# Output-projection bias in the second routing stage moved from the vector engine into the PSUM accumulation

A Trainium2 kernel in raw Bass, reviewed for correctness before it was run.

## The reference

~~~python
import numpy as np
import jax
import jax.numpy as jnp
def _softmax(x, axis=-1):
    return jax.nn.softmax(x, axis=axis)
def _gelu(x):
    return jax.nn.gelu(x, approximate=True)
def _silu(x):
    return jax.nn.silu(x)
def _sigmoid(x):
    return jax.nn.sigmoid(x)
def _layernorm(x, axis=-1, eps=1e-05):
    m = jnp.mean(x, axis=axis, keepdims=True)
    v = jnp.var(x, axis=axis, keepdims=True)
    return (x - m) / jnp.sqrt(v + eps)
def _scatter_add(tgt, idx, src, axis=0):
    return tgt.at[idx].add(src)
def _segment_sum(src, seg, n):
    return jax.ops.segment_sum(src, seg, n)
kernel_name = 'mk_macaron_d1_jaxref_r2_6da5e8'
def setup_inputs(seed: int=0):
    np.random.seed(seed)
    _w = jnp.asarray
    def _L0_attn_setup():
        import jax, jax.numpy as jnp
        import numpy as np
        D_MODEL = 512
        NHEAD = 16
        HEAD_DIM = D_MODEL // NHEAD
        MAX_POS = 1024
        def _rope_tables(seq_len, dim):
            inv_freq = 1.0 / 10000.0 ** (jnp.arange(0, dim, 2, dtype=jnp.float32) / dim)
            t = jnp.arange(seq_len, dtype=jnp.float32)[:, None]
            freqs = t * inv_freq[None, :]
            emb = jnp.concatenate([freqs, freqs], axis=-1)
            return (jnp.cos(emb), jnp.sin(emb))
        def _rotate_half(x):
            x1, x2 = jnp.split(x, 2, axis=-1)
            return jnp.concatenate([-x2, x1], axis=-1)
        def _apply_rope(x, cos, sin):
            c = cos[None, :, None, :]
            s = sin[None, :, None, :]
            return x * c + _rotate_half(x) * s
        key = jax.random.key(seed)
        ks = jax.random.split(key, 9)
        B, L, D = (4, 1024, D_MODEL)
        lim = 1.0 / np.sqrt(D)
        def lin(k):
            kw, kb = jax.random.split(k)
            W = jax.random.uniform(kw, (D, D), jnp.float32, -lim, lim)
            b = jax.random.uniform(kb, (D,), jnp.float32, -lim, lim)
            return (W, b)
        Wq, bq = lin(ks[0])
        Wk, bk = lin(ks[1])
        Wv, bv = lin(ks[2])
        Wo, bo = lin(ks[3])
        x = jax.random.normal(ks[4], (B, L, D), jnp.float32)
        return {'x': x, 'Wq': Wq, 'bq': bq, 'Wk': Wk, 'bk': bk, 'Wv': Wv, 'bv': bv, 'Wo': Wo, 'bo': bo}
    _L0_attn_in = _L0_attn_setup()
    def _L0_ffn_setup():
        import math
        import jax, jax.numpy as jnp
        import numpy as np
        CAPACITY_FACTOR = 1.25
        key = jax.random.key(seed)
        ks = jax.random.split(key, 5)
        B, S, H, F, E = (4, 2048, 512, 512, 32)
        scale_in = 1.0 / math.sqrt(H)
        scale_mid = 1.0 / math.sqrt(F)
        return {'x': jax.random.normal(ks[0], (B, S, H), dtype=jnp.float32), 'w_router': jax.random.normal(ks[1], (H, E), dtype=jnp.float32) * scale_in, 'w_gate': jax.random.normal(ks[2], (E, H, F), dtype=jnp.float32) * scale_in, 'w_up': jax.random.normal(ks[3], (E, H, F), dtype=jnp.float32) * scale_in, 'w_down': jax.random.normal(ks[4], (E, F, H), dtype=jnp.float32) * scale_mid}
    _L0_ffn_in = _L0_ffn_setup()
    _d = {'L0_attn_x': _L0_attn_in['x'], 'L0_attn_Wq': _L0_attn_in['Wq'], 'L0_attn_bq': _L0_attn_in['bq'], 'L0_attn_Wk': _L0_attn_in['Wk'], 'L0_attn_bk': _L0_attn_in['bk'], 'L0_attn_Wv': _L0_attn_in['Wv'], 'L0_attn_bv': _L0_attn_in['bv'], 'L0_attn_Wo': _L0_attn_in['Wo'], 'L0_attn_bo': _L0_attn_in['bo'], 'L0_ffn_w_router': _L0_ffn_in['w_router'], 'L0_ffn_w_gate': _L0_ffn_in['w_gate'], 'L0_ffn_w_up': _L0_ffn_in['w_up'], 'L0_ffn_w_down': _L0_ffn_in['w_down']}
    _x0 = _d['L0_attn_x']
    _d['L0_attn_x'] = jax.random.normal(jax.random.fold_in(jax.random.key(seed), 1), (8, 1024, 512), dtype=_x0.dtype)
    del _x0
    return _d
def reference(L0_attn_x, L0_attn_Wq, L0_attn_bq, L0_attn_Wk, L0_attn_bk, L0_attn_Wv, L0_attn_bv, L0_attn_Wo, L0_attn_bo, L0_ffn_w_router, L0_ffn_w_gate, L0_ffn_w_up, L0_ffn_w_down):
    def _L0_attn_ref(x, Wq, bq, Wk, bk, Wv, bv, Wo, bo):
        import jax, jax.numpy as jnp
        import numpy as np
        D_MODEL = 512
        NHEAD = 16
        HEAD_DIM = D_MODEL // NHEAD
        MAX_POS = 1024
        def _rope_tables(seq_len, dim):
            inv_freq = 1.0 / 10000.0 ** (jnp.arange(0, dim, 2, dtype=jnp.float32) / dim)
            t = jnp.arange(seq_len, dtype=jnp.float32)[:, None]
            freqs = t * inv_freq[None, :]
            emb = jnp.concatenate([freqs, freqs], axis=-1)
            return (jnp.cos(emb), jnp.sin(emb))
        def _rotate_half(x):
            x1, x2 = jnp.split(x, 2, axis=-1)
            return jnp.concatenate([-x2, x1], axis=-1)
        def _apply_rope(x, cos, sin):
            c = cos[None, :, None, :]
            s = sin[None, :, None, :]
            return x * c + _rotate_half(x) * s
        B, L, D = x.shape
        H, hd = (NHEAD, HEAD_DIM)
        q = (x @ Wq.T + bq).reshape(B, L, H, hd)
        k = (x @ Wk.T + bk).reshape(B, L, H, hd)
        v = (x @ Wv.T + bv).reshape(B, L, H, hd)
        cos, sin = _rope_tables(L, hd)
        q = _apply_rope(q, cos, sin)
        k = _apply_rope(k, cos, sin)
        scores = jnp.einsum('bqhd,bkhd->bhqk', q, k) / np.sqrt(hd).astype(np.float32)
        attn = jax.nn.softmax(scores, axis=-1)
        out = jnp.einsum('bhqk,bkhd->bqhd', attn, v).reshape(B, L, D)
        return out @ Wo.T + bo
    def _L0_ffn_ref(x, w_router, w_gate, w_up, w_down):
        import math
        import jax, jax.numpy as jnp
        import numpy as np
        CAPACITY_FACTOR = 1.25
        B, S, H = x.shape
        E = w_gate.shape[0]
        T = B * S
        C = int(math.ceil(CAPACITY_FACTOR * T / E))
        xt = x.reshape(T, H)
        logits = xt @ w_router
        probs = jax.nn.softmax(logits, axis=-1)
        top1 = jnp.argmax(probs, axis=-1)
        gate = jnp.take_along_axis(probs, top1[:, None], axis=1)[:, 0]
        onehot = jax.nn.one_hot(top1, E, dtype=jnp.int32)
        pos = jnp.cumsum(onehot, axis=0)[jnp.arange(T), top1] - 1
        accepted = pos < C
        slot = jnp.where(accepted, top1 * C + pos, E * C)
        buf = jnp.zeros((E * C + 1, H), dtype=x.dtype).at[slot].set(xt)
        buf = buf[:E * C].reshape(E, C, H)
        g = jnp.einsum('ech,ehf->ecf', buf, w_gate)
        u = jnp.einsum('ech,ehf->ecf', buf, w_up)
        y = jnp.einsum('ecf,efh->ech', jax.nn.silu(g) * u, w_down)
        out_tok = y.reshape(E * C, H)[jnp.clip(slot, 0, E * C - 1)]
        out_tok = jnp.where(accepted[:, None], out_tok * gate[:, None], 0.0)
        return (xt + out_tok).reshape(B, S, H)
    x = L0_attn_x
    x = x + 0.5 * _L0_ffn_ref(_layernorm(x, axis=-1), L0_ffn_w_router, L0_ffn_w_gate, L0_ffn_w_up, L0_ffn_w_down)
    x = x + _L0_attn_ref(_layernorm(x, axis=-1), L0_attn_Wq, L0_attn_bq, L0_attn_Wk, L0_attn_bk, L0_attn_Wv, L0_attn_bv, L0_attn_Wo, L0_attn_bo)
    x = x + 0.5 * _L0_ffn_ref(_layernorm(x, axis=-1), L0_ffn_w_router, L0_ffn_w_gate, L0_ffn_w_up, L0_ffn_w_down)
    return x
_drawn_inputs = setup_inputs
def setup_inputs(seed=0):
    import zlib
    import numpy as np
    out = dict(_drawn_inputs(seed))
    spreads = {}
    factors = {'L0_attn_Wq': 8.0,
     'L0_attn_bq': 8.0,
     'L0_attn_Wk': 8.0,
     'L0_attn_bk': 8.0,
     'L0_attn_Wv': 7.144,
     'L0_attn_bv': 5.339,
     'L0_attn_Wo': 4.475,
     'L0_attn_bo': 20.748}
    for name, (base, spread) in spreads.items():
        noise = np.random.default_rng([zlib.crc32(name.encode()), seed]).standard_normal(out[name].shape)
        drawn = base * np.exp(spread * noise) if base else spread * noise
        out[name] = jnp.asarray(drawn.astype(out[name].dtype))
    for name, factor in factors.items():
        out[name] = (out[name] * factor).astype(out[name].dtype)
    return out
~~~

## The kernel before

This version passed the check below.

Parts that the change does not touch are left out, as marked.

~~~python
import concourse.bass as bass
from concourse import mybir
from contextlib import ExitStack
F32 = mybir.dt.float32
F32R = mybir.dt.float32r
BF16 = mybir.dt.bfloat16
I32 = mybir.dt.int32
U32 = mybir.dt.uint32
ALU = mybir.AluOpType
ACT = mybir.ActivationFunctionType
AX = mybir.AxisListType
P = 128
B, L, D = 8, 1024, 512
T = B * L
NH, HD = 16, 32
E, F = 32, 512
C = (5 * T + 4 * E - 1) // (4 * E)
CP = C
NOSLOT = E * CP
META = 4
KD = D // P
KF = F // P
TJ = 4
GROUP = TJ * P
NG = T // GROUP
EPS = 1e-5
BANK = 512
# ... lines 28 to 45 left out
def rounds_ahead(eng, n, body):
    def pair(i, more=True):
        body(i, 0, (i, 1), (i + 1, 0) if more else None)
        body(i, 1, (i + 1, 0) if more else None, (i + 1, 1) if more else None)
# ... lines 50 to 87 left out
class Space:
    def __init__(self, nc, name):
        self.nc, self.name, self.ctx, self.sems = nc, name, ExitStack(), []
    def sb(self, name, shape, dt=F32):
        return self.ctx.enter_context(self.nc.sbuf_tensor(f"{self.name}_{name}", shape, dt))
    def ps(self, name, shape, dt=F32):
        return self.ctx.enter_context(self.nc.psum_tensor(f"{self.name}_{name}", shape, dt))
    def bank(self, name, n):
        return self.ps(name, [P, BANK])[:, 0:n]
    def sem(self, name):
        self.sems.append(self.ctx.enter_context(self.nc.semaphore(f"{self.name}_{name}")))
# ... lines 99 to 118 left out
def route(nc, name, moved, x_in, wr, cst, base_out, table, attn=None):
    S = Space(nc, name)
    sb, ps, sem = S.sb, S.ps, S.sem
    NX = 4
    NA = 3
    with S.ctx:
# ... lines 125 to 169 left out
        s_x = [sem(f"s_xin{b}") for b in range(NX)]
        s_stats = sem("s_stats")
        s_mv = sem("s_mv")
        s_std = sem("s_std")
        s_rstd = sem("s_rstd")
        s_xn = sem("s_xn")
        s_stdh = sem("s_stdh")
        s_hold = sem("s_hold")
        s_lin = sem("s_lin")
        s_base = sem("s_base")
        s_base_stored = S.pair(sem, "s_base_stored")
        s_tp = sem("s_tp")
        s_xnT = sem("s_xnT")
        s_logits = sem("s_logits")
        s_top = sem("s_top")
        s_shifted = sem("s_shifted")
        s_exp = sem("s_exp")
        s_onehot = sem("s_onehot")
        s_pos = sem("s_pos")
        s_slots = sem("s_slots")
        s_run = sem("s_run")
        s_scat = moved
        pick = Chain(sem("s_pick"), 4)
        place = Chain(sem("s_place"), 9)
        n_const = 5
        if attn:
            ao_in, woT, bo = attn
            bo_sb = sb("bo", [P, D])
            wraw = sb("wraw", [P, KD, D])
            wo = S.pair(sb, "wo", [P, KD, D], F32R)
            ao = [S.pair(sb, f"ao{b}", [P, KD, GROUP], F32R) for b in range(NA)]
            op = [ps(f"op{j}", [P, D]) for j in range(TJ)]
            s_wraw = sem("s_wraw")
            s_bo = sem("s_bo")
            s_ao = [sem(f"s_ao{b}") for b in range(NA)]
            s_wo = sem("s_wo")
            s_xb = sem("s_xb")
            s_op = sem("s_op")
            s_x2 = sem("s_x2")
        block = S.block()
        def x_ap(ap, r):
            return tiles(ap[r * GROUP:(r + 1) * GROUP, :])
        def ao_ap(part, r):
            return ao_in[part, r // 2:r // 2 + 1, :, r % 2 * GROUP:(r % 2 + 1) * GROUP].rearrange(
                "o (k p) q -> p (o k) q", p=P)
        @block.sync
        def _(sp):
            def load(r):
                sp.wait_ge(s_xn, past(TJ * (r - NX + 1)))
                sp.wait_ge(s_base, past(TJ * (r - NX + 1)))
                sp.dma_start(x[r % NX][:, :, :], x_ap(x_in, r)).then_inc(s_x[r % NX], 16)
            def load_ao(r):
                sp.wait_ge(s_op, past(TJ * (r - NA + 1)))
                for part in range(2):
                    sp.dma_start(ao[r % NA][part][:, :, :].bitcast(F32), ao_ap(part, r)).then_inc(s_ao[r % NA], 16)
            def store_base(r):
                sp.wait_ge(s_base, TJ * (r + 1))
                sp.dma_start(x_ap(base_out, r), base[r % 2][:, :, :]).then_inc(s_base_stored[r % 2], 16)
            if attn:
                sp.dma_start(wraw[:, :, :], woT.rearrange("(k p) n -> p k n", p=P)).then_inc(s_wraw, 16)
                load_ao(0)
            load(0)
            if attn:
                sp.dma_start(bo_sb[:, :], bo.rearrange("(o n) -> o n", o=1).broadcast_to([P, D])).then_inc(s_bo, 16)
            sp.dma_start(ident[:, :], cst["ident"]).then_inc(s_const, 16)
            sp.dma_start(wr_sb[:, :, :], wr.rearrange("(k p) e -> p k e", p=P)).then_inc(s_const, 16)
            if attn:
                load_ao(1)
            load(1)
            sp.dma_start(trif[:, :], cst["tri"]).then_inc(s_const, 16)
            sp.dma_start(iota[:, :], cst["iota"]).then_inc(s_const, 16)
            sp.dma_start(tokf[:, :], cst["tok"]).then_inc(s_const, 16)
            sp.wait_ge(s_memset, 5)
            sp.dma_start(table[0:NOSLOT, :].rearrange("(p n) o -> p (n o)", p=P),
                         unset[:, :, :].rearrange("p n o -> p (n o)")).then_inc(s_unset, 16)
            for r in range(2, NX):
                if attn and r < NA:
                    load_ao(r)
                load(r)
            for r in range(NG):
                store_base(r)
                if attn and r + NA < NG:
                    load_ao(r + NA)
                if r + NX < NG:
                    load(r + NX)
            for par in range(2):
                sp.wait_ge(s_base_stored[par], 16 * (NG // 2))
            sp.wait_ge(s_const, 16 * n_const)
            sp.wait_ge(s_unset, 16)
        @block.gpsimd
        def _(pool):
            nc.gpsimd.memset(ones[:, :], 1.0).then_inc(s_memset, 1)
            nc.gpsimd.memset(unset[:, :, 0:1], T).then_inc(s_memset, 1)
            nc.gpsimd.memset(unset[:, :, 1:META], 0).then_inc(s_memset, 1)
            nc.gpsimd.memset(eps[:, :], EPS).then_inc(s_memset, 1)
            nc.gpsimd.memset(run[:, :], 0.0).then_inc(s_memset, 1)
            pool.wait_ge(s_unset, 16)
            for r in range(NG):
                par = r % 2
                pool.wait_ge(s_slots, r + 1)
                for j in range(TJ):
                    nc.gpsimd.indirect_dma_start(
                        out=table[0:NOSLOT, :], out_offset=bass.IndirectOffsetOnAxis(ap=slot_i[par][:, j:j + 1], axis=0),
                        in_=pay[par][:, j, :], in_offset=None,
                        bounds_check=NOSLOT - 1, oob_is_err=False).then_inc(s_scat[par], 16)
            for par in range(2):
                pool.wait_ge(s_scat[par], 16 * TJ * (NG // 2))
        @block.scalar
        def _(act):
            act.wait_ge(s_memset, 5)
            def norm(r):
                act.wait_ge(s_mv, TJ * (r + 1))
                nc.scalar.activation(std[:, :], mv[:, :, 1], ACT.Sqrt, bias=eps[:, 0:1]).then_inc(s_std, 1)
            def copies(r, js):
                for j in js:
                    n = TJ * r + j
                    act.wait_ge(s_tp, n + 1)
                    act.wait_ge(s_logits, past(n - 1))
                    nc.scalar.activation(xnT[j % 2][:, :, :], tp[j % 2][:, :, :], ACT.Copy).then_inc(s_xnT, 1)
# ... lines 289 to 297 left out
                                         bias=shift[r % 2][:, j:j + 1],
                                         scale=grow[r % 2][:, j:j + 1]).then_inc(s_base, 1)
            norm(0)
            norm(1)
            copies(0, range(TJ))
            bases(0, range(TJ))
            for r in range(NG):
                exps(r)
                if r + 1 < NG:
                    copies(r + 1, (0, 1))
                    bases(r + 1, (0, 1))
                if r + 2 < NG and not attn:
                    norm(r + 2)
                if r + 1 < NG:
                    copies(r + 1, (2, 3))
                    bases(r + 1, (2, 3))
                if r + 2 < NG and attn:
                    norm(r + 2)
        @block.vector
        def _(dve):
            dve.wait_ge(s_memset, 5)
            if attn:
                dve.wait_ge(s_wraw, 16)
                nc.vector.tensor_copy(wo[0][:, :, :], wraw[:, :, :]).then_inc(s_wo, 1)
                dve.wait_ge(s_wo, 1)
                nc.vector.tensor_tensor(out=wo[1][:, :, :], in0=wraw[:, :, :], in1=wo[0][:, :, :].bitcast(F32),
                                        op=ALU.subtract).then_inc(s_wo, 1)
                dve.wait_ge(s_bo, 16)
            def bias(r):
                dve.wait_ge(s_x[r % NX], 16 * (r // NX + 1))
                nc.vector.tensor_tensor(out=x[r % NX][:, :, :], in0=x[r % NX][:, :, :],
                                        in1=bo_sb[:, :].unsqueeze(1).broadcast_to([P, TJ, D]),
                                        op=ALU.add).then_inc(s_xb, 1)
            def measure(r, js):
                b = r % NX
                dve.wait_ge(s_x[b], 16 * (r // NX + 1))
                if attn:
                    dve.wait_ge(s_xb, r + 1)
                for j in js:
                    n = TJ * r + j
                    if attn:
                        dve.wait_ge(s_op, n + 1)
                        nc.vector.tensor_tensor(out=x[b][:, j, :], in0=x[b][:, j, :], in1=op[j][:, :],
                                                op=ALU.add).then_inc(s_x2, 1)
                        dve.wait_ge(s_x2, n + 1)
                    dve.wait_ge(s_mv, past(n - 1))
                    nc.vector.bn_stats(stats[j % 2][:, :], x[b][:, j, :]).then_inc(s_stats, 1)
                    dve.wait_ge(s_stats, n + 1)
                    dve.wait_ge(s_std, r)
                    dve.wait_ge(s_xn, TJ * r)
                    nc.vector.bn_aggr(mv[:, j, :], stats[j % 2][:, :]).then_inc(s_mv, 1)
            def normalise(r):
                par = r % 2
                dve.wait_ge(s_std, r + 1)
                dve.wait_ge(s_mv, TJ * (r + 1))
                nc.vector.reciprocal(rstd[:, :], std[:, :]).then_inc(s_rstd, 1)
                nc.vector.tensor_scalar(stdh[:, :], std[:, :], 0.5, None, ALU.add).then_inc(s_stdh, 1)
                dve.wait_ge(s_rstd, r + 1)
                dve.wait_ge(s_tp, past(TJ * r - TJ))
                for j in range(TJ):
                    nc.vector.tensor_scalar(xn[par][:, j, :], x[r % NX][:, j, :], mv[:, j, 0:1], rstd[:, j:j + 1],
                                            ALU.subtract, ALU.mult).then_inc(s_xn, 1)
                dve.wait_ge(s_stdh, r + 1)
                dve.wait_ge(s_base, past(TJ * (r - 1)))
                nc.vector.tensor_scalar(grow[par][:, :], rstd[:, :], 0.5, 1.0, ALU.mult, ALU.add).then_inc(s_lin, 1)
                nc.vector.scalar_tensor_tensor(shift[par][:, :], mv[:, :, 0], -0.5, rstd[:, :],
                                               ALU.mult, ALU.mult).then_inc(s_lin, 1)
                nc.vector.tensor_copy(hold[par][:, :, 0], mv[:, :, 0]).then_inc(s_hold, 1)
                nc.vector.reciprocal(hold[par][:, :, 1], stdh[:, :]).then_inc(s_hold, 1)
            def choose(r):
# ... lines 368 to 373 left out
                nc.vector.tensor_tensor(out=shifted[:, :, :], in0=logits[:, :, :],
                                        in1=top[:, :, 0:1].broadcast_to([P, TJ, E]),
                                        op=ALU.subtract).then_inc(s_shifted, 1)
                dve.wait_ge(s_top, 2 * TJ * (r + 1))
                dve.wait_ge(s_shifted, r + 1)
# ... lines 379 to 388 left out
                dve.wait_ge(s_onehot, r + 1)
                pick.link(nc.vector.tensor_reduce(out=seen[:, :], in_=onehot[:, :, :].rearrange("p j e -> p e j"),
                                                  axis=AX.X, op=ALU.add))
            def slots(r):
                par = r % 2
                dve.wait_ge(s_pos, r + 1)
                nc.vector.tensor_tensor(out=run[:, :], in0=run[:, :], in1=seen[:, :], op=ALU.add).then_inc(s_run, 1)
                place.start(dve, r)
                place.link(nc.vector.tensor_tensor(out=picked[:, :, :], in0=posp[:, :, :], in1=onehot[:, :, :],
                                                   op=ALU.mult))
                place.link(nc.vector.tensor_reduce(out=pos[:, :], in_=picked[:, :, :], axis=AX.X, op=ALU.add))
                place.link(nc.vector.tensor_scalar(ok[:, :], pos[:, :], float(C), None, ALU.is_le))
                place.link(nc.vector.scalar_tensor_tensor(slot[:, :], idxf[:, :], float(CP), pos[:, :],
                                                          ALU.mult, ALU.add))
                place.link(nc.vector.scalar_tensor_tensor(slot2[:, :], slot[:, :], -1.0 - NOSLOT, ok[:, :],
                                                          ALU.add, ALU.mult))
                dve.wait_ge(s_scat[par], 16 * TJ * (r // 2))
                dve.wait_ge(s_hold, 2 * (r + 1))
                place.link(nc.vector.tensor_scalar(slot_i[par][:, :], slot2[:, :], float(NOSLOT), None, ALU.add))
                place.link(nc.vector.tensor_copy(pay[par][:, :, 0], tokf[:, :]))
                place.link(nc.vector.tensor_scalar(tokf[:, :], tokf[:, :], float(GROUP), None, ALU.add))
                place.link(nc.vector.tensor_copy(pay[par][:, :, 2:4].bitcast(F32), hold[par][:, :, :]))
                nc.vector.scalar_tensor_tensor(pay[par][:, :, 1].bitcast(F32), gate[:, :], 0.5, ok[:, :],
                                               ALU.mult, ALU.mult).then_inc(s_slots, 1)
                dve.wait_ge(s_slots, r + 1)
                dve.wait_ge(s_run, r + 1)
            for r in range(2):
                if attn:
                    bias(r)
                measure(r, range(TJ))
                if not attn or r == 0:
                    normalise(r)
                if r == 0:
                    dve.wait_ge(s_const, 16 * n_const)
                    nc.vector.tensor_copy(tri[:, :], trif[:, :]).then_inc(s_setup, 1)
            for r in range(NG):
                if attn and r + 1 < NG:
                    normalise(r + 1)
                choose(r)
                if attn:
                    gates(r)
                    if r + 2 < NG:
                        bias(r + 2)
                        measure(r + 2, (0, 1))
                    slots(r)
                    if r + 2 < NG:
                        measure(r + 2, (2, 3))
                else:
                    if r + 2 < NG:
                        measure(r + 2, (0, 1))
                    gates(r)
                    if r + 2 < NG:
                        measure(r + 2, (2, 3))
                    slots(r)
                    if r + 2 < NG:
                        normalise(r + 2)
        @block.tensor
        def _(pe):
            if attn:
                pe.wait_ge(s_wo, 2)
            def project(r, j):
                n = TJ * r + j
                pe.wait_ge(s_ao[r % NA], 16 * 2 * (r // NA + 1))
                pe.wait_ge(s_x2, past(n - TJ + 1))
                for k in range(KD):
                    last = matmul3(nc, op[j][:, :], [a[:, k, j * P:(j + 1) * P] for a in ao[r % NA]],
                                   [w[:, k, :] for w in wo], k == 0, k == KD - 1)
                last.then_inc(s_op, 1)
            def turn(r, j):
                n = TJ * r + j
                pe.wait_ge(s_xn, n + 1)
                pe.wait_ge(s_xnT, past(n - 1))
                for k in range(KD):
                    last = nc.tensor.transpose(tp[j % 2][:, k, :], xn[r % 2][:, j, k * P:(k + 1) * P], ident[:, :])
                last.then_inc(s_tp, 1)
            def products(r, j):
                pe.wait_ge(s_xnT, TJ * r + j + 1)
                pe.wait_ge(s_shifted, r)
                pe.wait_ge(s_top, 2 * TJ * r)
                for k in range(KD):
                    last = nc.tensor.matmul(logits[:, j, :], xnT[j % 2][:, k, :], wr_sb[:, k, :],
                                            start=k == 0, stop=k == KD - 1)
                last.then_inc(s_logits, 1)
            def positions(r):
                pe.wait_ge(s_setup, 1)
                pe.wait_ge(s_onehot, r + 1)
                pe.wait_ge(s_run, r)
                pe.wait_ge(s_slots, r)
                for j in range(TJ):
                    nc.tensor.matmul(posp[:, j, :], tri[:, :], onehot[:, j, :], start=True, stop=False)
                    for before in range(j):
                        nc.tensor.matmul(posp[:, j, :], ones[:, :], onehot[:, before, :], start=False, stop=False)
                    last = nc.tensor.matmul(posp[:, j, :], ones[:, :], run[:, :], start=False, stop=True)
                last.then_inc(s_pos, 1)
# ... lines 483 to 503 left out
def experts(nc, name, moved, rows, table, wg, wu, wd, cst):
    S = Space(nc, name)
    sb, ps, sem = S.sb, S.ps, S.sem
    DEPTH = 4
    FULL = C // P
    REST = C - FULL * P
    HALF = D // 2
    XW = FULL * D + HALF
    CT = FULL + 1
    KH = KD // 2
    with S.ctx:
# ... lines 515 to 553 left out
        N_META = 3
# ... lines 555 to 603 left out
        @block.gpsimd
        def _(pool):
            for h in range(2):
                nc.gpsimd.memset(side[h * REST:(h + 1) * REST, :], float(h)).then_inc(s_side, 1)
            pool.wait_ge(s_side, 2)
            def gather(i, b):
                e = number(i, b)
                pool.wait_ge(s_meta[b], 16 * N_META * (i + 1))
                pool.wait_ge(s_out[b], 16 * CT * i)
                pool.wait_ge(s_blank, b + 1)
                nc.gpsimd.tensor_scalar(half_i[b][:, :], meta[b][:, FULL, 0:1], 2.0, side[:, 0:1],
                                        ALU.mult, ALU.add).then_inc(s_half, 1)
                for c in range(FULL):
                    nc.gpsimd.indirect_dma_start(
                        out=piece(xg[b], c), out_offset=None, in_=rows,
                        in_offset=bass.IndirectOffsetOnAxis(ap=meta[b][:, c, 0:1], axis=0),
                        bounds_check=T - 1, oob_is_err=False).then_inc(s_xg[b], 16)
                pool.wait_ge(s_half, e + 1)
                nc.gpsimd.indirect_dma_start(
                    out=piece(xg[b], FULL), out_offset=None, in_=half_rows,
                    in_offset=bass.IndirectOffsetOnAxis(ap=half_i[b][:, 0:1], axis=0),
                    bounds_check=2 * T - 1, oob_is_err=False).then_inc(s_xg[b], 16)
            def scatter(i, b):
                e = number(i, b)
                pool.wait_ge(s_yc, CT * (e + 1))
                for c in range(FULL):
                    nc.gpsimd.indirect_dma_start(
                        out=rows, out_offset=bass.IndirectOffsetOnAxis(ap=meta[b][:, c, 0:1], axis=0),
                        in_=piece(xg[b], c), in_offset=None,
                        bounds_check=T - 1, oob_is_err=False).then_inc(s_out[b], 16)
                nc.gpsimd.indirect_dma_start(
                    out=half_rows, out_offset=bass.IndirectOffsetOnAxis(ap=half_i[b][:, 0:1], axis=0),
                    in_=piece(xg[b], FULL), in_offset=None,
                    bounds_check=2 * T - 1, oob_is_err=False).then_inc(s_out[b], 16)
            def step(i, b, left):
                if left >= 2:
# ... lines 640 to 644 left out
            for b in range(DEPTH):
                pool.wait_ge(s_out[b], 16 * CT * (E // DEPTH))
        def hi_weight(act, w, i, b):
            e, par = number(i, b), b % 2
# ... lines 649 to 652 left out
        def lo_weight(dve, w, i, b):
            e, par = number(i, b), b % 2
            dve.wait_ge(s_hi, 3 * e + w + 1)
            nc.vector.tensor_tensor(out=split[w][par][1][:, :, :], in0=raw[w][par][:, :, :],
                                    in1=split[w][par][0][:, :, :].bitcast(F32), op=ALU.subtract).then_inc(s_lo, 1)
        @block.scalar
        def _(act):
            def hi_x(i, b, m):
                e = number(i, b)
                act.wait_ge(s_tp, KH * e + m + 1)
                act.wait_ge(s_gu, KF * e)
                nc.scalar.activation(chunks(xT[0], m, 0, FULL * P), turned(m, False), ACT.Copy).then_inc(s_xh, 1)
                nc.scalar.activation(chunks(xT[0], m, FULL * P, C), turned(m, True), ACT.Copy).then_inc(s_xh, 1)
            def step(i, b, left):
                e = number(i, b)
# ... lines 668 to 686 left out
        def _(dve):
            for b in range(DEPTH):
                nc.vector.memset(xg[b][:, :], 0.0).then_inc(s_blank, 1)
            def normalise(i, b):
                e = number(i, b)
                dve.wait_ge(s_xg[b], 16 * CT * (i + 1))
                dve.wait_ge(s_tp, KH * e)
                for c in range(CT):
                    nc.vector.tensor_scalar(piece(xn, c), piece(xg[b], c), meta[b][:, c, 2:3].bitcast(F32),
                                            meta[b][:, c, 3:4].bitcast(F32),
                                            ALU.subtract, ALU.mult).then_inc(s_xn, 1)
            def lo_x(i, b, m):
                e = number(i, b)
                dve.wait_ge(s_xh, KD * e + 2 * m + 2)
                for rest in range(2):
                    lo, hi = (FULL * P, C) if rest else (0, FULL * P)
                    nc.vector.tensor_tensor(out=chunks(xT[1], m, lo, hi), in0=turned(m, rest),
                                            in1=chunks(xT[0], m, lo, hi).bitcast(F32),
                                            op=ALU.subtract).then_inc(s_xl, 1)
            def add_y(i, b, c):
                e = number(i, b)
                dve.wait_ge(s_y, CT * e + c + 1)
                nc.vector.scalar_tensor_tensor(piece(xg[b], c), yp[c % 2][:, 0:D if c < FULL else HALF],
                                               meta[b][:, c, 1:2].bitcast(F32),
                                               piece(xg[b], c), ALU.mult, ALU.add).then_inc(s_yc, 1)
            def step(i, b, left):
                e = number(i, b)
                nxt = ahead(i, b, 1)
                for f in range(KF):
# ... lines 716 to 724 left out
                    nc.vector.tensor_tensor(out=aT[1][:, f, :], in0=af[:, f, 0:FULL * P],
                                            in1=aT[0][:, f, :].bitcast(F32), op=ALU.subtract).then_inc(s_al, 1)
                    if left and f == 0:
                        lo_weight(dve, 0, *nxt)
# ... lines 729 to 818 left out
def qkv(nc, name, x_in, wT, bias, cst, q_out, k_out, v_out):
    S = Space(nc, name)
    sb, ps, sem = S.sb, S.ps, S.sem
    NB = 4
    NQ = 2 * KD
    NU = NQ // 2
    HALF = HD // 2
    with S.ctx:
# ... lines 827 to 877 left out
        N_CONST = 5
        ORDER = (0, 2, 1)
# ... lines 880 to 882 left out
        def _(sp):
            def load(i, par):
                sp.wait_ge(s_xa, past(TJ * (2 * i + par - 1)))
                sp.dma_start(x[par][:, :, :], rows(x_in, i, par)).then_inc(s_x[par], 16)
            def store_q(i, par, t):
                sp.wait_ge(s_ql, NQ * (2 * i + par) + t + 1)
# ... lines 889 to 903 left out
            for m in range(2):
                sp.dma_start(bqk[m][:, :], bias[m]).then_inc(s_const, 16)
            for dst, src in ((cos, cst["cos"]), (sin, cst["sin"])):
                sp.dma_start(dst[:, :], src).then_inc(s_const, 16)
            sp.dma_start(bv[:, :], bias[2].rearrange("(o n) -> o n", o=1).broadcast_to([P, D])).then_inc(s_const, 16)
            load(0, 1)
            def step(i, par, nxt, far):
# ... lines 911 to 925 left out
        @block.gpsimd
        def _(pool):
            nc.gpsimd.memset(eps[:, :], EPS).then_inc(s_memset, 1)
            def turn(i, par, u):
                n = NU * (2 * i + par) + u
                pool.wait_ge(s_mul, 4 * n + 3)
                nc.gpsimd.tensor_tensor(out=ac[u % 2][:, :], in0=ac[u % 2][:, :], in1=bs[u % 2][:, :],
                                        op=ALU.subtract).then_inc(s_rot, 1)
                pool.wait_ge(s_mul, 4 * n + 4)
                nc.gpsimd.tensor_tensor(out=bc[u % 2][:, :], in0=bc[u % 2][:, :], in1=as_[u % 2][:, :],
                                        op=ALU.add).then_inc(s_rot, 1)
            def lo_q(i, par, t):
                r = 2 * i + par
                q = (ac, bc)[t % 2][t // 2 % 2]
                pool.wait_ge(s_qh, NQ * r + t + 1)
                pool.wait_ge(s_q_stored[t % NB], 32 * (NQ // NB * r + t // NB))
                nc.gpsimd.tensor_tensor(out=ql[t % NB][:, :], in0=q[:, :], in1=qh[t % NB][:, :].bitcast(F32),
                                        op=ALU.subtract).then_inc(s_ql, 1)
            def step(i, par, nxt, far):
                for u in range(NU):
# ... lines 946 to 950 left out
        def _(act):
            act.wait_ge(s_memset, 1)
            def norm(i, par):
                r = 2 * i + par
                act.wait_ge(s_mv, TJ * (r + 1))
                nc.scalar.activation(std[:, :], mv[:, :, 1], ACT.Sqrt, bias=eps[:, 0:1]).then_inc(s_std, 1)
            def hi_w(m):
                act.wait_ge(s_wraw[m], 16)
# ... lines 959 to 988 left out
        def _(dve):
            dve.wait_ge(s_ident, 16)
            dve.wait_ge(s_memset, 1)
            def lo_w(m):
                dve.wait_ge(s_wh, ORDER.index(m) + 1)
                nc.vector.tensor_tensor(out=w[m][1][:, :, :], in0=wraw[m][:, :, :], in1=w[m][0][:, :, :].bitcast(F32),
                                        op=ALU.subtract).then_inc(s_w, 1)
            def measure(i, par, js):
                r = 2 * i + par
                dve.wait_ge(s_x[par], 16 * (i + 1))
                for j in js:
                    dve.wait_ge(s_mv, past(TJ * r + j - 1))
# ... lines 1001 to 1008 left out
            def normalise(i, par):
# ... lines 1010 to 1015 left out
                for j in range(TJ):
                    nc.vector.tensor_scalar(xa[:, j, :], x[par][:, j, :], mv[:, j, 0:1], rstd[:, j:j + 1],
                                            ALU.subtract, ALU.mult).then_inc(s_xa, 1)
            def lo_x(i, par, j):
                n = TJ * (2 * i + par) + j
                dve.wait_ge(s_xh, n + 1)
                nc.vector.tensor_tensor(out=xT[par][1][:, :, j * P:(j + 1) * P], in0=tp[j % 2][:, :, :],
                                        in1=xT[par][0][:, :, j * P:(j + 1) * P].bitcast(F32),
                                        op=ALU.subtract).then_inc(s_xl, 1)
            def multiply(i, par, t):
                n = NQ * (2 * i + par) + t
# ... lines 1027 to 1031 left out
                for out, table in ((ac, cos), (as_, sin)) if t % 2 == 0 else ((bs, sin), (bc, cos)):
                    nc.vector.scalar_tensor_tensor(out[u % 2][:, :], pp[t % NB][:, :],
                                                   bqk[t // KD][:, t % KD:t % KD + 1], table[:, pos],
                                                   ALU.add, ALU.mult).then_inc(s_mul, 1)
            def copy_v(i, par, j):
                n = TJ * (2 * i + par) + j
                dve.wait_ge(s_vp, n + 1)
                dve.wait_ge(s_v_stored[j], 16 * (2 * i + par))
                nc.vector.tensor_tensor(out=v[j][:, :, :],
                                        in0=vp[j % 2][:, :].rearrange("p (h d) -> p h d", h=NH),
                                        in1=bv[:, :].rearrange("p (h d) -> p h d", h=NH), op=ALU.add).then_inc(s_v, 1)
            def step(i, par, nxt, far):
                for u in range(NU):
# ... lines 1045 to 1109 left out
def attention(nc, name, q_in, k_in, v_in, cst, ao_out, sums, inverse):
    S = Space(nc, name)
    sb, ps, sem = S.sb, S.ps, S.sem
    NP = B * NH // 2
    KT = L // P
    HALF = L // 2
    SCALE = 1.0 / float(HD) ** 0.5
    CH = 4 * KT
    NM = CH + 1
    NG2 = KT // 2
    NB = 3
    DEPTH = 4
    RING = 8
    TURN = 3
    ROW = TURN + 2
    FIRST = KT - TURN
    NA, NZ = 10, 3
    ZT = 2 * L // P
    ADDED = (0, 2, 6, 8)
    JOINED = 4
    PLACE = (0, 1, 1, 2)
    READY = (6, 8, 10)
    TOTALS = {0: 0, 2: 1, 3: 2}
    with S.ctx:
# ... lines 1134 to 1176 left out
        N_OUT = 8
        N_IN = 3 + 3 + 1
# ... lines 1179 to 1187 left out
        def _(sp):
# ... lines 1189 to 1204 left out
            def give_sums(p):
                sp.wait_ge(s_zo, p + 1)
                for h in range(2):
                    for c in range(2):
                        sp.dma_start(sums[2 * p + h:2 * p + h + 1, half(c)],
                                     z[p % 2][(2 * h + c) * HD:(2 * h + c) * HD + 1, :]).then_inc(s_z_stored, 16)
                sp.wait_ge(s_z_stored, 16 * 4 * (p + 1))
                sp.dma_start(zt[p % 2][:, :], pair_rows(sums, p).rearrange(
                    "h (b t) -> (h b) t", t=ZT)).then_inc(s_zt, 16)
            def take_inverse(p):
# ... lines 1215 to 1219 left out
                for h in range(2):
                    for c in range(2):
                        sp.dma_start(zi[p % 2][tile(h, c), :], inverse[2 * p + h:2 * p + h + 1, half(c)].broadcast_to(
                            [HD, HALF])).then_inc(s_zi, 16)
            def store(p):
                sp.wait_ge(s_ol, p + 1)
# ... lines 1226 to 1250 left out
        @block.gpsimd
        def _(pool):
            for par in range(2):
                nc.gpsimd.memset(big[par][:, :, :, :], 0.0).then_inc(s_memset, 1)
            nc.gpsimd.memset(ones[:, :], 1.0).then_inc(s_memset, 1)
            pool.wait_ge(s_memset, 3)
            for b in range(DEPTH):
                nc.gpsimd.memset(kst[b][3 * HD:4 * HD, :, :].bitcast(F32), -1.0).then_inc(s_memset, 1)
            def add(p, g, h):
                pool.wait_ge(s_exp, CH * p + 4 * (2 * g + 1) + 2 * h + 2)
                if g < 2:
                    pool.wait_ge(s_z, past(NZ * (p - 1) + g + 1))
                if g == 2:
                    pool.wait_ge(s_add, NA * p + JOINED + h + 1)
                if g == 3:
                    pool.wait_ge(s_z, NZ * p)
                nc.gpsimd.tensor_tensor(out=pairsum[h][PLACE[g]][:, :], in0=pr[h][2 * g % RING][:, :],
                                        in1=pr[h][(2 * g + 1) % RING][:, :], op=ALU.add).then_inc(s_add, 1)
            def join(p, h):
                pool.wait_ge(s_add, NA * p + ADDED[1] + h + 1)
                nc.gpsimd.tensor_tensor(out=pairsum[h][0][:, :], in0=pairsum[h][0][:, :],
                                        in1=pairsum[h][1][:, :], op=ALU.add).then_inc(s_add, 1)
            def scale(p):
                pool.wait_ge(s_o, p + 1)
                pool.wait_ge(s_zi, 16 * 4 * (p + 1))
                nc.gpsimd.tensor_tensor(out=o[p % 2][:, :], in0=o[p % 2][:, :], in1=zi[p % 2][:, :],
                                        op=ALU.mult).then_inc(s_on, 1)
            def rest(p):
                pool.wait_ge(s_oh, p + 1)
                nc.gpsimd.tensor_tensor(out=ol[p % 2][:, :], in0=o[p % 2][:, :], in1=oh[p % 2][:, :].bitcast(F32),
                                        op=ALU.subtract).then_inc(s_ol, 1)
            def step(i, b, left):
                p = DEPTH * i + b
# ... lines 1284 to 1344 left out
        def _(dve):
# ... lines 1346 to 1363 left out
            def copy_row(i, b):
                dve.wait_ge(s_row, DEPTH * i + b + 1)
                for c in range(2):
                    nc.vector.tensor_copy(qst[b][3 * HD:4 * HD, 0, half(c)], zp[tile(0, c), :]).then_inc(s_rowq[0], 1)
            def invert(p):
                dve.wait_ge(s_zt, 16 * (p + 1))
# ... lines 1370 to 1394 left out
        def _(pe):
            pe.wait_ge(s_const, 16)
            pe.wait_ge(s_memset, 3 + DEPTH)
            def rough(i, b, n):
# ... lines 1399 to 1403 left out
                nc.tensor.matmul(mx[n % NB][:, :], qst[b][0:3 * HD, h, qt * P:(qt + 1) * P],
                                 kst[b][0:3 * HD, h, half(c)], start=True, stop=True).then_inc(s_mx, 1)
            def row(i, b):
                p = DEPTH * i + b
                pe.wait_ge(s_max, NM * (p + 1))
# ... lines 1409 to 1415 left out
            def scores(p, b, kt, x):
# ... lines 1417 to 1420 left out
                nc.tensor.matmul(st[(4 * kt + x) % NB][:, :], kst[b][:, h, kt * P:(kt + 1) * P],
                                 qst[b][:, h, c * HALF:(c + 1) * HALF], start=True, stop=True).then_inc(s_st, 1)
            def products(p, b, kt):
                pe.wait_ge(s_exp, CH * p + 4 * kt + 4)
# ... lines 1425 to 1479 left out
def macaron(nc, x, wq, bq, wk, bk, wv, bv, wo, bo, w_router, w_gate, w_up, w_down,
            c_ident, c_tri, c_iota, c_tok, c_cos, c_sin, out):
    cst = {"ident": c_ident, "tri": c_tri, "iota": c_iota, "tok": c_tok, "cos": c_cos, "sin": c_sin}
    def dram(name, shape, dt=F32):
        return nc.dram_tensor(name, shape, dt, kind="Internal").ap()
# ... lines 1485 to 1492 left out
    moved = {n: [nc.alloc_semaphore(name=f"{n}_moved_{k}") for k in range(many)]
# ... lines 1494 to 1501 left out
def constants(np):
    inv = (np.float32(1.0) / np.float32(10000.0) ** (np.arange(0, HD, 2, dtype=np.float32) / np.float32(HD))).astype(np.float32)
    angle = np.arange(L, dtype=np.float32)[None, :] * np.tile(inv, 2 * P // HD)[:, None]
    t = np.arange(P)
    return {
        "c_ident": np.eye(P, dtype=np.float32),
        "c_tri": (t[:, None] <= t[None, :]).astype(np.float32),
        "c_iota": np.tile(np.arange(E, dtype=np.float32), (P, 1)),
# ... lines 1510 to 1513 left out
def kernel(**inputs):
# ... lines 1515 to 1537 left out
    aps = {n: nc.dram_tensor(f"in_{n}", a.shape, mybir.dt.from_np(a.dtype), kind="ExternalInput").ap()
           for n, a in arrays.items()}
    out = nc.dram_tensor("out", (T, D), F32, kind="ExternalOutput").ap()
# ... lines 1541 to 1544 left out
~~~

## The change

The routing stage that follows attention used to add the output bias to each loaded x group with a broadcast VectorE add. The new version adds it on TensorE, as the first matmul of each projection group. The bias is split into a rounded F32R high part in row 0 and a remainder in row 32 of `bo_sb`. The stationary matrix `both` holds ones in those two rows and zeros elsewhere, so its product is high plus low on every output partition. This removes a full-width VectorE pass per group and the semaphore that ordered it.

~~~diff
--- before.py
+++ after.py
@@ -193,18 +193,21 @@
         place = Chain(sem("s_place"), 9)
         n_const = 5
         if attn:
             ao_in, woT, bo = attn
-            bo_sb = sb("bo", [P, D])
+            bo_raw = sb("bo_raw", [P, D])
+            bo_sb = sb("bo", [P, D], F32R)
+            both = sb("both", [P, P], F32R)
             wraw = sb("wraw", [P, KD, D])
             wo = S.pair(sb, "wo", [P, KD, D], F32R)
             ao = [S.pair(sb, f"ao{b}", [P, KD, GROUP], F32R) for b in range(NA)]
             op = [ps(f"op{j}", [P, D]) for j in range(TJ)]
             s_wraw = sem("s_wraw")
             s_bo = sem("s_bo")
+            s_blank = sem("s_blank")
+            s_split = sem("s_split")
             s_ao = [sem(f"s_ao{b}") for b in range(NA)]
             s_wo = sem("s_wo")
-            s_xb = sem("s_xb")
             s_op = sem("s_op")
             s_x2 = sem("s_x2")
         block = S.block()
         def x_ap(ap, r):
@@ -229,9 +232,11 @@
                 sp.dma_start(wraw[:, :, :], woT.rearrange("(k p) n -> p k n", p=P)).then_inc(s_wraw, 16)
                 load_ao(0)
             load(0)
             if attn:
-                sp.dma_start(bo_sb[:, :], bo.rearrange("(o n) -> o n", o=1).broadcast_to([P, D])).then_inc(s_bo, 16)
+                sp.wait_ge(s_blank, 1)
+                for row in (0, HD):
+                    sp.dma_start(bo_raw[row:row + 1, :], bo.rearrange("(o n) -> o n", o=1)).then_inc(s_bo, 16)
             sp.dma_start(ident[:, :], cst["ident"]).then_inc(s_const, 16)
             sp.dma_start(wr_sb[:, :, :], wr.rearrange("(k p) e -> p k e", p=P)).then_inc(s_const, 16)
             if attn:
                 load_ao(1)
@@ -257,8 +262,15 @@
             sp.wait_ge(s_const, 16 * n_const)
             sp.wait_ge(s_unset, 16)
         @block.gpsimd
         def _(pool):
+            if attn:
+                nc.gpsimd.memset(bo_raw[:, :], 0.0).then_inc(s_blank, 1)
+                nc.gpsimd.memset(both[:, :].bitcast(F32), 0.0).then_inc(s_blank, 1)
+                pool.wait_ge(s_blank, 2)
+                for row in (0, HD):
+                    nc.gpsimd.memset(both[row:row + 1, :].bitcast(F32), 1.0).then_inc(s_blank, 1)
+                pool.wait_ge(s_blank, 4)
             nc.gpsimd.memset(ones[:, :], 1.0).then_inc(s_memset, 1)
             nc.gpsimd.memset(unset[:, :, 0:1], T).then_inc(s_memset, 1)
             nc.gpsimd.memset(unset[:, :, 1:META], 0).then_inc(s_memset, 1)
             nc.gpsimd.memset(eps[:, :], EPS).then_inc(s_memset, 1)
@@ -321,19 +333,16 @@
                 nc.vector.tensor_copy(wo[0][:, :, :], wraw[:, :, :]).then_inc(s_wo, 1)
                 dve.wait_ge(s_wo, 1)
                 nc.vector.tensor_tensor(out=wo[1][:, :, :], in0=wraw[:, :, :], in1=wo[0][:, :, :].bitcast(F32),
                                         op=ALU.subtract).then_inc(s_wo, 1)
-                dve.wait_ge(s_bo, 16)
-            def bias(r):
-                dve.wait_ge(s_x[r % NX], 16 * (r // NX + 1))
-                nc.vector.tensor_tensor(out=x[r % NX][:, :, :], in0=x[r % NX][:, :, :],
-                                        in1=bo_sb[:, :].unsqueeze(1).broadcast_to([P, TJ, D]),
-                                        op=ALU.add).then_inc(s_xb, 1)
+                dve.wait_ge(s_bo, 32)
+                nc.vector.tensor_copy(bo_sb[:, :], bo_raw[:, :]).then_inc(s_split, 1)
+                dve.wait_ge(s_split, 1)
+                nc.vector.tensor_tensor(out=bo_sb[HD:HD + 1, :], in0=bo_raw[HD:HD + 1, :],
+                                        in1=bo_sb[HD:HD + 1, :].bitcast(F32), op=ALU.subtract).then_inc(s_split, 1)
             def measure(r, js):
                 b = r % NX
                 dve.wait_ge(s_x[b], 16 * (r // NX + 1))
-                if attn:
-                    dve.wait_ge(s_xb, r + 1)
                 for j in js:
                     n = TJ * r + j
                     if attn:
                         dve.wait_ge(s_op, n + 1)
@@ -412,10 +421,8 @@
                                                ALU.mult, ALU.mult).then_inc(s_slots, 1)
                 dve.wait_ge(s_slots, r + 1)
                 dve.wait_ge(s_run, r + 1)
             for r in range(2):
-                if attn:
-                    bias(r)
                 measure(r, range(TJ))
                 if not attn or r == 0:
                     normalise(r)
                 if r == 0:
@@ -427,9 +434,8 @@
                 choose(r)
                 if attn:
                     gates(r)
                     if r + 2 < NG:
-                        bias(r + 2)
                         measure(r + 2, (0, 1))
                     slots(r)
                     if r + 2 < NG:
                         measure(r + 2, (2, 3))
@@ -445,15 +451,18 @@
         @block.tensor
         def _(pe):
             if attn:
                 pe.wait_ge(s_wo, 2)
+                pe.wait_ge(s_split, 2)
+                pe.wait_ge(s_blank, 4)
             def project(r, j):
                 n = TJ * r + j
                 pe.wait_ge(s_ao[r % NA], 16 * 2 * (r // NA + 1))
                 pe.wait_ge(s_x2, past(n - TJ + 1))
+                nc.tensor.matmul(op[j][:, :], both[:, :], bo_sb[:, :], start=True, stop=False)
                 for k in range(KD):
                     last = matmul3(nc, op[j][:, :], [a[:, k, j * P:(j + 1) * P] for a in ao[r % NA]],
-                                   [w[:, k, :] for w in wo], k == 0, k == KD - 1)
+                                   [w[:, k, :] for w in wo], False, k == KD - 1)
                 last.then_inc(s_op, 1)
             def turn(r, j):
                 n = TJ * r + j
                 pe.wait_ge(s_xn, n + 1)
~~~

## The check

The check is the build for the chip, then a run in the instruction-level simulator with its race detector on. The run must end, and the outputs must be finite and agree with the reference within bounds. The ways it can end:

A. it passes
B. a data race: two accesses to the same memory (SBUF, PSUM or DRAM) that nothing orders, a PSUM bank conflict among them
C. a semaphore race: a wait that different increments can meet, or an increment or clear that is not ordered with a wait and can change what the wait sees
D. deadlock or hang: instructions wait on each other for ever, whether the build finds the cycle, the simulator stops, or the run times out
E. NaN or inf turns up in an output or on the way
F. wrong values: finite, but they differ from the reference by more than the check allows
G. a read of memory that was never written or still holds another tile's data, or an access out of bounds
H. the build refuses the kernel: no space, an operand or instruction that the hardware rules do not allow, or a check of the builder such as low-precision accumulation
I. the chip stops the program with an error

## The review, before the run

**Operand contents.** `both` is zeroed in full, and `pool.wait_ge(s_blank, 2)` precedes the memsets of 1.0 in rows 0 and 32. `bo_raw` is zeroed in full before two DMAs write those same rows. `tensor_copy(bo_sb[:, :], bo_raw[:, :])` then fills all 128 rows of `bo_sb`. The K=128 matmul therefore reads no unwritten byte, and 126 of its rows contribute 0·0. Each output partition receives `bo_sb[0] + bo_sb[32]`.

**Ordering of `bo_raw`.** The Pool memset is the first increment of `s_blank`, and SP holds both DMAs behind `sp.wait_ge(s_blank, 1)`. The second increment comes from a later Pool instruction. Each Q7 core takes instructions in order and an instruction completes when all eight are done, so the `both` memset cannot complete first. The passing kernel already relies on partial counts of back-to-back Pool increments, as in `join` waiting on `s_add`. VectorE waits for `s_bo` at 32, the full count of two DMAs. It is also behind `s_memset` 5, which Pool begins only after `s_blank` 4.

**Ordering of `bo_sb`.** The copy raises `s_split` to 1 and VectorE waits for it. The subtract then rewrites row 32 in place, element on element, and raises it to 2. TensorE waits for `s_split` 2 and `s_blank` 4 once, and neither operand is written again.

**PSUM.** `op[j]` is one whole bank. The bias matmul follows `pe.wait_ge(s_x2, past(n - TJ + 1))`, so VectorE has read the previous contents first. It carries `start=True`. Every `matmul3` now passes `False` for start, so no later matmul clears the bank's written bits and discards the bias. The stop stays on `k == KD - 1`, and `s_op` still rises once per tile. No bank is added.

**Removed work.** `bias(r)` waited for the x load, and `measure` keeps `dve.wait_ge(s_x[b], 16 * (r // NX + 1))` before its first touch of x. `s_xb` had only VectorE as producer and consumer in the code shown. The x add, `s_x2`, bn_stats and normalise chain is unchanged, as is the reload guard on `s_xn` and `s_base`.

**Deadlock.** Pool's new prologue waits only on its own memsets. SP waits on Pool's first memset, VectorE on SP's DMAs, and TensorE on VectorE. No edge returns, and Pool's first outside wait, `s_unset`, still comes after all its memsets. The stage without attention runs none of this, because each use is guarded and `project` is needed only with attention.

**Legality.** Single-row operands start at partitions 0 and 32, and both SBUF inputs of the subtract start at 32, in the same quadrant. A memset through `.bitcast(F32)` on a matmul operand has a precedent in `kst`. F32-to-F32R copy and subtract have precedents in the `wo` split. Both new matmul operands are F32R, with N=512 filling one bank.

**Space.** The addition is 2.5 KiB per partition (`bo_raw` 2 KiB, `both` 0.5 KiB). The large visible buffers come to about 145 KiB: x 32, `ao` 48, `wo` and `wraw` 24, with `base` and `xn` at about 16 each. The Trainium skill's SBUF page gives about 208 KiB usable.

**Numerics.** Ones and zeros are exact. The bias is carried as high plus low, the same split the projection operands have, and accumulates in fp32. Its magnitude reaches about 0.92, so the residual is small beside the product's own rounding. A token near a top-1 tie could in principle change expert, but the old order of adds carried rounding of similar size.

**Least trust.** The partial wait `sp.wait_ge(s_blank, 1)` on a semaphore with four increments deserves the least trust, followed by the effect of new rounding on routing ties. The first is closed by same-engine completion order.

Chances: A 91%, B 2%, C 2%, D 1%, E 0.5%, F 1.5%, G 0.5%, H 1%, I 0.5%.

Forecast: A

## The result

The version passed the check. It also gave the right result on a Trainium2 chip.

## An earlier try

An earlier version of this change failed with a data race:

~~~text
RaceCondition: Serialization hazard (Pool instruction with Q7 core 0 writing SBUF partitions 32-47 then Pool instruction with Q7 core 2 writing SBUF partitions 32-47): the earlier instruction is Pool instruction #1336 and engine Pool is only synchronized with Pool instructions through #1334 when the current instruction issues; two Q7 cores both reading, or both writing, the same 16 SBUF partitions at the same time can corrupt data and hang the Pool engine (seen on trn2 hardware). Make the Pool engine wait for the earlier instruction's completion before it issues the current one.
Earlier instruction:
I-45047 :  PL Memset out=[dt.float32@r2_both_set+4096:[[128, 1], [1, 128]]] mode=Const constant=1065353216  update:S[r2_s_blank]++1
Current instruction:
I-45048 :  PL Memset out=[dt.bfloat16@r2_ones_set:[[128, 128], [1, 128]]] mode=Const constant=16256  update:S[r2_s_memset]++1
~~~

From that version to this one:

~~~diff
--- before.py
+++ after.py
@@ -263,18 +263,19 @@
             sp.wait_ge(s_unset, 16)
         @block.gpsimd
         def _(pool):
             if attn:
                 nc.gpsimd.memset(bo_raw[:, :], 0.0).then_inc(s_blank, 1)
                 nc.gpsimd.memset(both[:, :].bitcast(F32), 0.0).then_inc(s_blank, 1)
                 pool.wait_ge(s_blank, 2)
                 for row in (0, HD):
                     nc.gpsimd.memset(both[row:row + 1, :].bitcast(F32), 1.0).then_inc(s_blank, 1)
+                pool.wait_ge(s_blank, 4)
             nc.gpsimd.memset(ones[:, :], 1.0).then_inc(s_memset, 1)
             nc.gpsimd.memset(unset[:, :, 0:1], T).then_inc(s_memset, 1)
             nc.gpsimd.memset(unset[:, :, 1:META], 0).then_inc(s_memset, 1)
             nc.gpsimd.memset(eps[:, :], EPS).then_inc(s_memset, 1)
             nc.gpsimd.memset(run[:, :], 0.0).then_inc(s_memset, 1)
             pool.wait_ge(s_unset, 16)
             for r in range(NG):
                 par = r % 2
                 pool.wait_ge(s_slots, r + 1)
~~~

## Which parts matter

Each of these was run through the same check:

- the change without its part at lines 449 to 455 (from `def project(r, j):`) of the kernel before: gave wrong values ("output 0 (8, 1024, 512): relative error 5.459e-02 (under 2e-2 is asked for); farthest at (6, 436, 67): -0.6787273287773132 for 0.549211323261261")

## Why

**Pool prologue.** The earlier try decides this place. It lacked only `pool.wait_ge(s_blank, 4)`, Pool's second wait on `s_blank`, and failed with a data race.

The first instruction in the message writes 1.0 (1065353216) at `r2_both_set+4096`. A row of `both` has 128 elements, so 4096 is row 32. The second is the memset of `ones` over all 128 partitions. They share no byte. The message has Q7 core 0 writing partitions 32-47 for the one-row memset, and core 2 writing those partitions for the full one.

Pool was synchronised "through #1334" and the earlier instruction is #1336. That fits a wait of 2 covering the two zeroing memsets, with the row memsets as #1335 and #1336. Waiting for 4 completes both before `ones` starts.

The existing `pool.wait_ge(s_blank, 2)` stands between the full zeroing of `both` and its row writes. For row 32 the bytes conflict there and, going by the message, so does the core assignment. Dropping it was not run.

**Bias matmul.** With the `project` part left out, start returned to `k == 0` and nothing added the bias. The relative error was 5.459e-02 against 2e-2. So this matmul is the only place where the bias enters, and the check notices its absence.

The `False` passed to `matmul3` is the other half. The Trainium skill's PSUM page says a start-flagged matmul clears the written bits of the whole bank on the quadrants it writes. Keeping `k == 0` beside the new matmul would, on the chip, overwrite the bias. That combination was not run.

**Bank reuse.** The bias matmul is now the first write to `op[j]`. It comes after `pe.wait_ge(s_x2, past(n - TJ + 1))`. Tile n-4 used the same bank, and its VectorE read brings `s_x2` to n-3, which is the value awaited. Placed above that wait, the matmul could overwrite a bank still being read; not run.

**Split operand.** SP issues the row DMAs after the zeroing of `bo_raw`, by `sp.wait_ge(s_blank, 1)`. VectorE waits for `s_bo` at 32, which is two DMAs of 16. The subtract reads what the copy wrote, so `dve.wait_ge(s_split, 1)` is needed. The Trainium skill's VectorE page reports stale same-engine reads without a semaphore. TensorE waits for both `s_split` increments.

In this version TensorE's `pe.wait_ge(s_blank, 4)` is also implied. `s_split` requires VectorE to pass `s_memset` 5, and Pool raises `s_memset` only after `s_blank` 4.

**Removed semaphore.** `measure` still waits for `s_x[b]`, so x is loaded before its first use. `s_xb` ordered one VectorE write that no longer exists.

**Not settled.** No run removes the low part in row 32, so whether the bound needs the split is unknown. No run removes the waits on `s_split`, `s_bo`, or TensorE's wait on `s_blank`. The passing run does not show how near the error came to 2e-2.

## On a chip

This version also gave the right result on a Trainium2 chip, so the values are not left to the simulator alone. One correct chip run does not by itself prove the ordering. The earlier try's tool message says that this kind of Pool overlap can corrupt data and hang the engine and was seen on trn2 hardware, but no chip run of that try is shown.

## The review in hindsight

The forecast was right. One step that carried it was the PSUM paragraph: the bias matmul carries its group's only start flag, `matmul3` gets `False`, and the write follows the `s_x2` wait. The run without that part confirms that the bias enters there alone.

The review has one real gap. It used `s_blank` 4 on Pool as a link in VectorE's ordering and never asked why Pool waits for its own row memsets before touching an unrelated buffer. That wait is what separates this version from the failing try. The review's reasoning, "Each Q7 core takes instructions in order and an instruction completes when all eight are done", supports the `s_blank` 1 wait between two full-height memsets. It does not cover a one-row memset at partition 32 followed by a full-height one, where the tool has a different core writing the same partitions. That pair went unexamined, although in this version `pool.wait_ge(s_blank, 4)` orders it; the doubt went to `sp.wait_ge(s_blank, 1)`, which held.

A smaller slip is in the space estimate. The items listed sum to 136 KiB, not about 145, which does not affect the conclusion.

## What to carry to other kernels

When GpSimd instructions covering different partition ranges follow each other, check the order per 16-partition group and per Q7 core, even where they touch different buffers. In the earlier try a one-row memset at partition 32 and a full-height memset of another tensor raced until Pool waited for the first. When a term moves into a PSUM accumulation as its first matmul, move the start flag to it from the matmul that used to be first, and keep the new matmul behind the wait that frees the bank.
